# A change to a kernel

A Trainium2 kernel in Tile. Each change is traced through the code before it is run; then its result is given, and at the end why.

## The inputs

From the reference program:

~~~python
kernel_name = 'mk_gnn_resnorm_d1_gnn_r8_91c47e'
~~~

The reference program's inputs, by name, type and shape:

~~~text
x: float32 [6250, 128]
src: int32 [106250]
dst: int32 [106250]
edge_attr_64: float32 [106250, 64]
edge_weight: float32 [106250]
node_vec: float32 [6250]
L0_gnn_time_w: float32 [32]
L0_gnn_time_b: float32 [32]
L0_gnn_Wq1: float32 [128, 128]
L0_gnn_bq1: float32 [128]
L0_gnn_Wk1: float32 [128, 128]
L0_gnn_bk1: float32 [128]
L0_gnn_Wv1: float32 [128, 128]
L0_gnn_bv1: float32 [128]
L0_gnn_We1: float32 [96, 128]
L0_gnn_Ws1: float32 [128, 128]
L0_gnn_bs1: float32 [128]
L0_gnn_Wq2: float32 [128, 128]
L0_gnn_bq2: float32 [128]
L0_gnn_Wk2: float32 [128, 128]
L0_gnn_bk2: float32 [128]
L0_gnn_Wv2: float32 [128, 128]
L0_gnn_bv2: float32 [128]
L0_gnn_We2: float32 [96, 128]
L0_gnn_Ws2: float32 [128, 128]
L0_gnn_bs2: float32 [128]
L0_gnn_bn_g: float32 [128]
L0_gnn_bn_b: float32 [128]
~~~

## The kernel

This version passes the check below. Parts that the changes do not touch are left out, as marked.

~~~python
from contextlib import ExitStack
import concourse.bass as bass
import concourse.tile as tile
from concourse import mybir
from concourse._compat import with_exitstack
F32 = mybir.dt.float32
I32 = mybir.dt.int32
AF = mybir.ActivationFunctionType
OP = mybir.AluOpType
AX = mybir.AxisListType
P = 128
D = 128
H = 2
C = D // H
MSG = 64
TD = 32
ED = TD + MSG
GT = 4
GE = GT * P
# ... lines 20 to 34 left out
T = 8
CE = T * P
NN = P // H
NQ = 4
GN = NN // NQ
GH = P // NQ
QE = CE // NQ
NC = 104
NG = NQ * NC
EW = ED + 1
BITS = 8
PAD = 1 << 13
EC = ED + 2 * BITS
FW = 1 + D + EC
# ... lines 49 to 54 left out
def general(ctx: ExitStack, tc: tile.TileContext, x, src, dst, edge_attr_64, edge_weight, node_vec,
# ... lines 56 to 58 left out
    E = src.shape[0]
    NB = -(-N // P)
    NP = NB * P
    NF = N // P
    NR = N - NF * P
    EP = next(p for p in range(P, 0, -1) if E % p == 0)
    EC = E // EP
    G = E // GE + NB
    const = ctx.enter_context(tc.tile_pool(name="const", bufs=1))
    dram = ctx.enter_context(tc.tile_pool(name="dram", bufs=1, space=bass.MemoryType.DRAM))
# ... lines 69 to 80 left out
    before = const.tile([P, P], F32, name="before")
    nc.vector.tensor_scalar(before, jp, 0.0, None, op0=OP.is_gt)
# ... lines 83 to 96 left out
    order = ctx.enter_context(ExitStack())
    op = order.enter_context(tc.tile_pool(name="order", bufs=1))
    dsti = op.tile([EP, EC], I32, name="dsti")
    nc.sync.dma_start(dsti, dst.rearrange("(p j) -> p j", j=EC))
    srci = op.tile([EP, EC], I32, name="srci")
    nc.sync.dma_start(srci, src.rearrange("(p j) -> p j", j=EC))
    ew = op.tile([EP, EC], F32, name="ew")
    nc.sync.dma_start(ew, edge_weight.rearrange("(p j) -> p j", j=EC))
# ... lines 105 to 115 left out
    for c, w in ((1, conv1), (2, conv2)):
# ... lines 117 to 120 left out
        for i, m in enumerate("kvs"):
# ... lines 122 to 142 left out
    hi_i = op.tile([EP, EC], I32, name="hi_i")
    nc.vector.tensor_scalar(hi_i, dsti, 7, None, op0=OP.arith_shift_right)
    lo_i = op.tile([EP, EC], I32, name="lo_i")
    nc.vector.tensor_scalar(lo_i, dsti, P - 1, None, op0=OP.bitwise_and)
    hi = op.tile([EP, EC], F32, name="hi")
    nc.vector.tensor_copy(hi, hi_i)
    lo1 = op.tile([EP, EC], F32, name="lo1")
    nc.vector.tensor_scalar(lo1, lo_i, 1.0, None, op0=OP.add)
    srcf = op.tile([EP, EC], F32, name="srcf")
    nc.vector.tensor_copy(srcf, srci)
    with tc.tile_pool(name="ow", bufs=2) as ow, tc.tile_pool(name="ops", bufs=1, space=bass.MemoryType.PSUM) as ops:
        per = op.tile([EP, NB], F32, name="per")
        for b in range(NB):
            oh = ow.tile([EP, EC], F32, name="oh")
# ... lines 157 to 180 left out
        nc.vector.tensor_scalar(rows, blk, float(P), row, op0=OP.mult, op1=OP.add)
# ... lines 182 to 186 left out
        posf = op.tile([EP, EC], F32, name="posf")
        nc.vector.memset(posf, -1.0)
        for b in range(NB):
            oh = ow.tile([EP, EC], F32, name="oh")
            nc.vector.tensor_scalar(oh, hi, float(b), None, op0=OP.is_equal)
            run = ow.tile([EP, EC], F32, name="run")
            nc.vector.tensor_tensor_scan(run, ones[:EP, 0:1].to_broadcast([EP, EC]), oh, off[:, b:b + 1],
                                         OP.mult, OP.add)
            hit = ow.tile([EP, EC], F32, name="hit")
            nc.vector.tensor_mul(hit, run, oh)
            nc.vector.tensor_add(posf, posf, hit)
        pos = op.tile([EP, EC], I32, name="pos")
        nc.vector.tensor_copy(pos, posf)
    skip = const.tile([P, NB, D], F32, name="skip")
    def project(c, b0, n, hT, kv_d, qt_d, work, psum):
        wq, bqs, wkvs, bkvs, _ = wt[c]
# ... lines 203 to 205 left out
        qs = work.tile([P, 4, P], F32, name="qs", tag="qs")
# ... lines 207 to 209 left out
        kv = work.tile([P, 4, w], F32, name=f"kv{c}", tag="kv")
# ... lines 211 to 218 left out
    with tc.tile_pool(name="pw", bufs=2) as pw, tc.tile_pool(name="pps", bufs=2, space=bass.MemoryType.PSUM) as pps:
        for b0 in range(0, NB, 4):
# ... lines 221 to 224 left out
            xt = pw.tile([P, GE], F32, name="xt")
            nc.scalar.copy(xt[:, :n * P], pt[:, :n * P])
            project(1, b0, n, xt[:, :n * P], kv1_d, qt1_d, pw, pps)
    ecols = max(j for j in range(1, 26) if EC % j == 0)
    ea3 = edge_attr_64.rearrange("(p j) d -> p j d", j=EC)
    with tc.tile_pool(name="rw", bufs=3) as rwp:
        for j0 in range(0, EC, ecols):
# ... lines 232 to 237 left out
            for j in range(ecols):
# ... lines 239 to 241 left out
                tc.declare_no_dep(s.ins, group="records", reason="each edge has a slot of its own")
# ... lines 243 to 246 left out
    def encode(r, kv, work):
        def t3(name):
            return work.tile([P, GT, TD], F32, name=name)
        shape = [P, GT, TD]
        rel = work.tile([P, GT], F32, name="rel")
# ... lines 252 to 255 left out
        k = t3("turns")
        nc.vector.tensor_scalar(k, arg, INV_2PI, ROUND, op0=OP.mult, op1=OP.add)
        nc.vector.tensor_scalar(k, k, ROUND, None, op0=OP.subtract)
        for part in (PI_A, PI_B, PI_C):
            nc.vector.scalar_tensor_tensor(arg, k, -part, arg, op0=OP.mult, op1=OP.add)
# ... lines 261 to 267 left out
    def conv(c, kv_d, qt_d, agg_d):
        we = wt[c][4]
        w = 2 * D + (c == 1)
        with ExitStack() as cs:
            load = cs.enter_context(tc.tile_pool(name=f"load{c}", bufs=3))
            work = cs.enter_context(tc.tile_pool(name=f"work{c}", bufs=3))
            state = cs.enter_context(tc.tile_pool(name=f"state{c}", bufs=2))
            p_tr = cs.enter_context(tc.tile_pool(name=f"p_tr{c}", bufs=3, space=bass.MemoryType.PSUM))
            p_s = cs.enter_context(tc.tile_pool(name=f"p_s{c}", bufs=2, space=bass.MemoryType.PSUM))
            p_pt = cs.enter_context(tc.tile_pool(name=f"p_pt{c}", bufs=2, space=bass.MemoryType.PSUM))
            p_av = cs.enter_context(tc.tile_pool(name=f"p_av{c}", bufs=1, space=bass.MemoryType.PSUM))
# ... lines 279 to 284 left out
            def front(g):
# ... lines 286 to 301 left out
                if c == 1:
                    encode(r, kv, work)
# ... lines 304 to 311 left out
                kve = work.tile([P, GT, 2, D], F32, name="kve")
# ... lines 313 to 317 left out
                kt = work.tile([P, GE], F32, name="kt")
# ... lines 319 to 322 left out
                mask = work.tile([P, GE], F32, name="mask")
                nc.vector.tensor_scalar(mask, pd, row1, MASKED, op0=OP.not_equal, op1=OP.mult)
                return qt, kve, kt, mask
            def back(g, qt, kve, kt, mask):
                nonlocal m, den, acc
                rowsg = rows[:, g:g + 1]
                s = work.tile([P, H, GE], F32, name="s")
                top = work.tile([P, H], F32, name="top")
                for h in range(H):
                    ps = p_s.tile([P, GE], F32, name="ps")
                    nc.tensor.matmul(ps, qt[h * C:(h + 1) * C, :], kt[h * C:(h + 1) * C, :], start=True, stop=True)
                    nc.vector.tensor_tensor_reduce(s[:, h, :], ps, mask, 1.0, MASKED, OP.add, OP.max,
                                                   top[:, h:h + 1])
                mp = work.tile([P, H], F32, name="mp")
# ... lines 337 to 339 left out
                neg = work.tile([P, H], F32, name="neg")
                nc.vector.tensor_scalar(neg, m, -1.0, None, op0=OP.mult)
                drop = work.tile([P, H], F32, name="drop")
                nc.vector.tensor_add(drop, mp, neg)
                keep = work.tile([P, H], F32, name="keep")
                nc.scalar.activation(keep, drop, AF.Exp)
                nc.vector.tensor_scalar(keep, keep, same[:, g:g + 1], None, op0=OP.mult)
                sums = work.tile([P, H], F32, name="sums")
                pv = p_av.tile([P, H, C], F32, name="pv")
                for h in range(H):
# ... lines 350 to 354 left out
                    pt = work.tile([P, GT, P], F32, name="pt")
# ... lines 356 to 367 left out
                inv = work.tile([P, H], F32, name="inv")
                nc.vector.tensor_scalar(inv, den, 1e-30, None, op0=OP.max)
                nc.vector.reciprocal(inv, inv)
                res = work.tile([P, D], F32, name="res")
# ... lines 372 to 380 left out
    with ExitStack() as bs:
        one = bs.enter_context(tc.tile_pool(name="bn1", bufs=1))
        pw = bs.enter_context(tc.tile_pool(name="bnw", bufs=2))
        pps = bs.enter_context(tc.tile_pool(name="bnp", bufs=2, space=bass.MemoryType.PSUM))
        hT = one.tile([P, NP], F32, name="hT")
        for b0 in range(0, NB, 4):
            n = min(4, NB - b0)
            a = pw.tile([P, 4, D], F32, name="a")
# ... lines 389 to 394 left out
        mu = one.tile([P, 1], F32, name="mu")
# ... lines 396 to 398 left out
        sq = one.tile([P, N], F32, name="sq")
        var = one.tile([P, 1], F32, name="var")
        nc.scalar.activation(sq, hT[:, :N], AF.Square, accum_out=var)
        nc.vector.tensor_scalar(var, var, 1.0 / N, EPS, op0=OP.mult, op1=OP.add)
        std = one.tile([P, 1], F32, name="std")
        nc.scalar.activation(std, var, AF.Sqrt)
        scale = one.tile([P, 1], F32, name="scale")
        nc.vector.reciprocal(scale, std)
        nc.vector.tensor_mul(scale, scale, bng)
        for b0 in range(0, NB, 4):
# ... lines 409 to 411 left out
            project(2, b0, n, hT[:, cols], kv2_d, qt2_d, pw, pps)
    conv(2, kv2_d, qt2_d, agg2_d)
    with tc.tile_pool(name="ln", bufs=2) as ln:
# ... lines 415 to 441 left out
def load_features(nc, pl, x, node_vec):
    N = x.shape[0]
    NF = N // P
    NR = N - NF * P
    rows = pl.rows = pl.hT[:, :NF * (1 + D)].rearrange("p (b d) -> p b d", d=1 + D)
    pl.cuts = list(zip(range(0, NF, 12), [*range(12, NF, 12), NF]))
    nc.sync.dma_start(pl.times, node_vec[:NF * P].rearrange("(p b) -> p b", b=NF))
    for i, (b0, b1) in enumerate(pl.cuts):
# ... lines 450 to 453 left out
def pass_features(nc, pl, dram, N):
    NF = pl.rows.shape[1]
    pl.xv_d = dram.tile([N, 1 + D], F32, name="xv_d")
    to = pl.xv_d[:NF * P, :].rearrange("(p b) d -> p b d", b=NF)
    for i, (b0, b1) in enumerate(pl.cuts):
        nc.vector.tensor_copy(pl.rows[:, b0:b1, 0], pl.times[:, b0:b1])
        nc.sync.dma_start(to[:, b0:b1], pl.rows[:, b0:b1])
# ... lines 461 to 463 left out
def room(nc, pl, const, c, w, brief=None):
# ... lines 465 to 468 left out
    pl.raw[c] = (wq, wk, web, bq, bk)
    pl.web[c] = web
    pl.ws[c] = ws
# ... lines 472 to 482 left out
def load_others(nc, pl, const, conv2, bn_g, bn_b):
    for i, (to, ap) in enumerate(pl.later):
        nc.sync.dma_start(to, ap)
        if i % 2:
            yield
    pl.bs2 = broadcast(nc, const, "fbs2", conv2["bs"], D)
    yield
    pl.bng = load_column(nc.sync, const, "fbng", bn_g)
    pl.bnb = load_column(nc.sync, const, "fbnb", bn_b)
    yield
def matrices(nc, pl, c, const, bank, brief=None):
    wq, wk, web, bq, bk = pl.raw[c]
    turned = []
    for i, w in enumerate((wq, wk, web)):
# ... lines 497 to 505 left out
        turned.append(t)
        yield
    wqt, wkt, wett = turned
    for i, kt in enumerate((wkt, wett)):
        for h in range(H):
# ... lines 511 to 517 left out
            b = const.tile([P, 1], F32, name=f"fb{c}{h}{i}")
            nc.vector.tensor_scalar(b, pb[:, 0:1], -1.0 / C ** 0.5, None, op0=OP.mult)
            pl.mats[c].append((a, b))
            yield
    if c == 0:
        pl.mats[c].append((pl.ws[0], pl.bs1))
def codes(nc, pl, const, mw, bank):
    cn = mw.tile([P, P], F32, name="fcn")
    nc.vector.memset(cn, 0.0)
    bits = mw.tile([P, BITS], I32, name="fnbits")
    nc.vector.tensor_tensor(bits, pl.lanes.to_broadcast([P, BITS]), pl.bitm, OP.bitwise_and)
    nc.vector.tensor_scalar(cn[:, ED:ED + BITS], bits, 0.0, APART, op0=OP.not_equal, op1=OP.mult)
    nc.vector.tensor_scalar(cn[:, ED + BITS:EC], bits, 0.0, APART, op0=OP.is_equal, op1=OP.mult)
    pt = bank()
    nc.tensor.transpose(pt, cn, pl.ident)
    pl.code = const.tile([P, P], F32, name="fcode")
    nc.vector.tensor_copy(pl.code, pt)
def tables(nc, pl, c, fT, b0, work, bank):
    o = work.tile([P, GE, H, 2], F32, name="fo", tag="fo", bufs=1)
    for i, (a, b) in enumerate(pl.mats[c]):
        pg = bank()
        pl.step = nc.tensor.matmul(pg, a, fT, start=True, stop=True)
        if i == 2 * H:
            skip = work.tile([P, GE], F32, name="fskip", tag="fskip", bufs=1)
            nc.scalar.activation(skip, pg, AF.Identity, bias=b)
            nc.scalar.dma_start(pl.skip_d[:, b0 * GE:(b0 + 1) * GE], skip)
        elif i < H:
            nc.scalar.activation(o[:, :, i, 0], pg, AF.Identity, bias=b)
        else:
            nc.vector.scalar_tensor_tensor(
                o[:, :, i - H, 1].rearrange("p (b n) -> p b n", n=P), pg.rearrange("p (b n) -> p b n", n=P), b,
                pl.code[:, None, :].to_broadcast([P, GE // P, P]), op0=OP.add, op1=OP.add)
        if i == 2 * H - 1:
            nc.scalar.dma_start(pl.tab_d[c][:, b0 * GE:(b0 + 1) * GE], o)
        yield
def turn_features(nc, pl, mp, N):
    xT = pl.xT
    NF = pl.rows.shape[1]
    nc.vector.memset(xT[:, N:], 0.0)
    lanes = xT[:, :NF * P].rearrange("d (p b) -> d b p", b=NF)
    for b0 in range(0, NF, 4):
        n = min(4, NF - b0)
        px = mp.tile([P, 4, P], F32, name="fpx")
        for i in range(n):
            nc.tensor.transpose(px[:, i], pl.rows[:, b0 + i, 1:], pl.ident)
        eng = nc.scalar.copy if b0 // 4 % 2 else nc.vector.tensor_copy
        eng(lanes[:, b0:b0 + n], px[:, :n])
    if N > NF * P:
        px = mp.tile([P, 4, P], F32, name="fpx")
        nc.tensor.transpose(px[:, 0], pl.rest[:, 1:], pl.ident)
        nc.vector.tensor_copy(xT[:, NF * P:N], px[:, 0, :N - NF * P])
@with_exitstack
def ordered(ctx: ExitStack, tc: tile.TileContext, pl, x, dst, edge_attr_64, conv2, bn_g, bn_b, out):
    nc = tc.nc
    N = x.shape[0]
    E = dst.shape[0]
    NP = pl.NP
    hT = pl.hT
    ident, wv, web, tw, tb = pl.ident, pl.wv, pl.web, pl.tw, pl.tb
    const = ctx.enter_context(tc.tile_pool(name="fconst", bufs=1))
    dram = ctx.enter_context(tc.tile_pool(name="fdram", bufs=1, space=bass.MemoryType.DRAM))
    h_d = dram.tile([N + NN, D], F32, name="h_d")
    hn_d = dram.tile([N, D], F32, name="hn_d")
    at_round = [0]
    stats = const.tile([P, -(-N // GE), 6], F32, name="fstats")
    res_d = dram.tile([NP, D], F32, name="res_d")
    ea_d = dram.tile([NC, P, T * EC], F32, name="ea_d")
    et_d = dram.tile([NC, EC, CE], F32, name="et_d")
    xT = pl.xT = const.tile([P, NP], F32, name="fxT")
    def bounds(j):
        return max(0, N - GN * (NG - j)), min(N - GN if j % NQ else N - NN, GN * j)
    def window(k, g):
        if k == NC - 1:
            return range(2 * g - 3, 2 * g + 1)
        return range(max(2 * g - 1, 0 if k == 0 else -1), 2 * g + 2 + (k == g == 0))
    whole = (E - (NC - 1) * CE) // P
    qpi = const.tile([P, 1], F32, name="qpi")
    nc.vector.memset(qpi, HALF_PI)
    eps = const.tile([NN, 1], F32, name="feps")
    nc.vector.memset(eps, EPS)
# ... lines 598 to 604 stand in the diff
            nc.vector.tensor_scalar(lane[:, 2:3], lane[:, 0:1], GH * i - 0.5, -float(GH), op0=OP.is_gt, op1=OP.mult)
            nc.vector.tensor_add(lane[:, 1:2], lane[:, 1:2], lane[:, 2:3])
        nc.vector.tensor_add(lane[:, 3:4], lane[:, 0:1], lane[:, 1:2])
        own = lane[:, 3:4]
        nbq = pl.nbf[:, :NG].rearrange("a (c i) -> a c i", i=NQ)
        away = const.tile([1, 3, NQ, NC], F32, name="faway")
        for i in range(NQ):
            nc.vector.tensor_sub(away[:, 0, i], nbq[:, :, i], nbq[:, :, 0])
        nc.vector.tensor_sub(away[:, 1].rearrange("a i c -> a c i"), pl.nbf[:, 1:].rearrange("a (c i) -> a c i", i=NQ), nbq)
        nc.vector.tensor_scalar(away[:, 1], away[:, 1], 0.0, None, op0=OP.max)
        past = const.tile([1, NQ, NC], F32, name="fpast")
        nc.vector.tensor_add(past, away[:, 0], away[:, 1])
        for q in range(NQ):
            nc.vector.tensor_sub(away[:, 2, q], past[:, NQ - 1], past[:, q])
        pg = pl.bank().rearrange("p (i c) -> p i c", c=P)
# ... lines 620 to 629 stand in the diff
        nc.vector.tensor_add(target, target, spare)
    AHEAD = 4
    SINGLE, LATE = 43, 85
    def encoded(j):
        return j - 3 if SINGLE <= j < LATE else j - 2
    RAW = 6
    hidden = list(range(-(-N // GE)))
    def conv(c, extra, first_blocks=None):
        cs = ExitStack()
        load = cs.enter_context(tc.tile_pool(name=f"fload{c}", bufs=6 if c else AHEAD + 3))
        work = cs.enter_context(tc.tile_pool(name=f"fwork{c}", bufs=2))
        small = cs.enter_context(tc.tile_pool(name=f"fsmall{c}", bufs=3))
        p_tr = cs.enter_context(tc.tile_pool(name=f"fp_tr{c}", bufs=4, space=bass.MemoryType.PSUM))
        p_s = cs.enter_context(tc.tile_pool(name=f"fp_s{c}", bufs=2 if c else 1, space=bass.MemoryType.PSUM))
        p_a = cs.enter_context(tc.tile_pool(name=f"fp_a{c}", bufs=2, space=bass.MemoryType.PSUM))
        pl.bank = lambda: p_tr.tile([P, GE], F32, name="fpg", tag="tr")
        if c == 0:
            p_e = cs.enter_context(tc.tile_pool(name="fp_e", bufs=1, space=bass.MemoryType.PSUM))
            angles = p_e.tile([P, GE], F32, name="fangles")
# ... lines 649 to 655 stand in the diff
            for _ in range(min(n, len(outgoing))):
                to, rows = outgoing.pop(0)
                nc.sync.dma_start(to, rows)
        groups = [slice(g * GH, (g + 1) * GH) for g in range(NQ)]
        done = []
        def fetch(k):
            s = ch[k] = Plan()
            s.behind = ch.get(k - 1)
            if c:
                send()
            s.nb = []
            for j in range(NQ * k, NQ * k + NQ):
                lo, hi = bounds(j)
                s.nb.append(lo if lo == hi else N - GN * (NG - j) if j >= NG - NQ else
                            nc.sync.value_load(pl.nbs[0:1, j:j + 1], min_val=lo, max_val=hi))
            s.f = load.tile([P, T * FW], F32, name="ff")
            s.e = s.f[:, :T * EC].rearrange("p (t d) -> p t d", d=EC)
            s.x = s.f[:, T * EC:].rearrange("p (t d) -> p t d", d=1 + D)
            attr = slice(TD, ED)
            if k == NC - 1:
                nc.vector.memset(s.x[:, whole:], 0.0)
            if c:
                nc.sync.dma_start(s.f[:, :T * EC], ea_d[k])
            elif k < NC - 1:
                nc.sync.dma_start(s.e[:, :, attr], edge_attr_64[k * CE:(k + 1) * CE, :].rearrange("(t p) d -> p t d", p=P))
            else:
                e0 = k * CE + whole * P
                nc.vector.memset(s.e[:, whole:], 0.0)
                nc.sync.dma_start(s.e[:, :whole, attr], edge_attr_64[k * CE:e0, :].rearrange("(t p) d -> p t d", p=P))
                nc.sync.dma_start(s.e[:E - e0, whole, attr], edge_attr_64[e0:, :])
            s.tab = load.tile([P, NN * H, 2], F32, name="ftab")
            for g, r in enumerate(groups):
                nc.sync.dma_start(s.tab[:, r], pl.tab_d[c][:, bass.ds(s.nb[g], GN)].rearrange("p n h w -> p (n h) w"))
            if c == 0:
# ... lines 690 to 696 stand in the diff
                send()
        def mark(k):
            e = ch[k].e
            bits = small.tile([P, T, BITS], I32, name="fbits")
            nc.vector.tensor_tensor(bits, pl.dsts[:, :, k:k + 1].to_broadcast([P, T, BITS]),
                                    pl.bitm[:, None, :].to_broadcast([P, T, BITS]), OP.bitwise_and)
            nc.vector.tensor_scalar(e[:, :, ED:ED + BITS], bits, 0.0, None, op0=OP.is_equal)
            nc.vector.tensor_scalar(e[:, :, ED + BITS:], bits, float(NN), None, op0=OP.min)
        def gather(k, rows, behind=None):
            f = ch[k].x
            for t in rows:
                if k == NC - 1 and t > whole:
                    continue
                row = nc.gpsimd.indirect_dma_start(
                    out=f[:, t, :D + 1 - c], out_offset=None, in_=(h_d[:N, :] if k < RAW else hn_d) if c else pl.xv_d,
                    in_offset=bass.IndirectOffsetOnAxis(ap=pl.srcs[:, t, k:k + 1], axis=0))
                if behind is not None:
                    tc.add_manual_dep(row.ins, behind.ins.name, together, reason="the row gathers of a chunk keep TensorE's pace")
                    behind = None
        shape = [P, T, TD]
        def lead(k):
            return 3 if c else AHEAD
        def yield_first(bring):
            if not c:
                bring(range(T))
                return
            bring(range(5))
            bring(range(5, T), pl.step)
            first_blocks()
        def hide(n):
            step = None
            for b0 in hidden[:n]:
                step = put_rows(hn_d, b0, *turned_rows(b0, small.tile([P, GE // P, P], F32, name="fhn", bufs=4)))
            del hidden[:n]
            return step
        args, turned = [], []
        def encode(k):
            s = ch[k]
            if not args:
                args.append(work.tile([P, 2, T, TD], F32, name="farg"))
            arg = args[0][:, len(args) - 1]
            args.append(k)
            rel = work.tile([P, T], F32, name="frel")
            nc.vector.tensor_sub(rel, s.x[:, :, 0], pl.ew[:, :, k])
            nc.vector.tensor_mul(arg, rel[:, :, None].to_broadcast(shape), rate[:, None, :].to_broadcast(shape))
            nc.vector.tensor_add(arg, arg, phase[:, None, :].to_broadcast(shape))
            nc.vector.tensor_scalar(turn, arg, INV_2PI, 0.25, op0=OP.mult, op1=OP.add)
            nc.vector.tensor_scalar(turn, turn, ROUND, ROUND, op0=OP.add, op1=OP.subtract)
            for part in (PI_A, PI_B, PI_C):
                nc.vector.scalar_tensor_tensor(arg, turn, -part, arg, op0=OP.mult, op1=OP.add)
            nc.vector.tensor_scalar(arg, arg, -3 * HALF_PI, HALF_PI, op0=OP.max, op1=OP.min)
        def sine():
            arg, *of = args
            args.clear()
            for i, k in enumerate(of):
                nc.scalar.activation(ch[k].e[:, :, :TD], arg[:, i], AF.Sin, bias=qpi)
            turned.extend(of)
        def place():
            for k in turned:
                nc.sync.dma_start(ea_d[k], ch[k].f[:, :T * EC])
            turned.clear()
# ... lines 758 to 766 stand in the diff
            if c and k < RAW:
                nc.scalar.activation(s.ft[:, u * GE:(u + 1) * GE], px, AF.Relu, bias=pl.shift, scale=pl.scale)
            else:
                nc.scalar.copy(s.ft[:, u * GE:(u + 1) * GE], px)
            if c:
                return last
            pe = p_tr.tile([P, GE], F32, name="fpe", tag="tr")
            for t in range(4):
                last = nc.tensor.transpose(pe[:EC, t * P:(t + 1) * P], s.e[:, u * 4 + t], ident)
            nc.scalar.copy(s.et[:, u * GE:(u + 1) * GE], pe[:EC])
            if u:
                nc.sync.dma_start(et_d[k], s.et)
            return last
        def score(k):
            s = ch[k]
            n = len(window(k, 0)) * P
# ... lines 783 to 799 stand in the diff
            s = ch[k]
            low = small.tile([P, 1], F32, name="flow")
            nc.vector.tensor_reduce(low, s.ps, AX.X, OP.min)
            s.bias = small.tile([P, 1], F32, name="fm")
            nc.vector.tensor_scalar(s.bias, low, HIGHEST, None, op0=OP.min)
        def weigh(k):
            s = ch[k]
            s.s = work.tile([P, GE], F32, name="fs")
            nc.scalar.activation(s.s[:, :s.ps.shape[1]], s.ps, AF.Exp, bias=s.bias, scale=-1.0)
        def turn_weights(k):
            s = ch[k]
            s.pt = work.tile([P, GE], F32, name="fpt")
            n = len(window(k, 0))
            pp = p_tr.tile([P, GE], F32, name="fppt", tag="tr")
            for t in range(n):
                last = nc.tensor.transpose(pp[:, t * P:(t + 1) * P], s.s[:, t * P:(t + 1) * P], ident)
            nc.scalar.copy(s.pt[:, :n * P].rearrange("p (g t c) -> p t g c", g=NQ, c=GH),
                           pp[:, :n * P].rearrange("p (t g c) -> p t g c", g=NQ, c=GH))
            return last
        def gather_sums(k):
            s = ch[k]
            bank = p_a.tile([P, 2, 2 * P], F32, name="fpa")
            s.pa = bank[:, 0]
            s.po = bank[:, 1].rearrange("p (i n) -> p i n", i=2)
            tiles = [window(k, g) for g in range(NQ)]
            n = len(tiles[0])
            todo = [(g, 1, t) for t in range(n) for g in range(NQ)]
            pairs = [g for g in range(0, NQ, 2) if tiles[g][-1] == tiles[g + 1][0] and len({*tiles[g], *tiles[g + 1]}) == 2 * n - 1]
            if len(pairs) == NQ // 2:
                todo = [(g, 2, n - 1) for g in pairs] + [(g, 1, t + g % 2) for t in range(n - 1) for g in range(NQ)]
            steps = []
            for at, (g, of, t) in enumerate(todo):
                i = tiles[g][t]
                f = (s if i >= 0 else s.behind).f
                both = bass.AP(tensor=f.tensor, offset=f.offset + i % T * EC,
                               ap=[f.ap[0], [T * EC + i % T * (1 + D) + 1 - c - i % T * EC, 2], [1, D]])
                steps.append(nc.tensor.matmul(s.pa[g * GH:(g + of) * GH].rearrange("p (a d) -> p a d", a=2),
                                              s.pt[:, (g * n + t) * GH:(g * n + t + of) * GH], both,
                                              start=of == 2 or of == 1 and len(todo) == NQ * n and t == 0,
                                              stop=at >= len(todo) - NQ))
            return steps[len(steps) // 3], steps[2 * len(steps) // 3], steps[-1]
        def divide(k):
            s = ch[k]
            inv = small.tile([P, 1], F32, name="finv")
            nc.vector.tensor_scalar(inv, s.pa[:, ED:EW], 1e-30, None, op0=OP.max)
            nc.vector.reciprocal(inv, inv)
            s.a = small.tile([P, 2 * P], F32, name="fa", bufs=2)
            nc.vector.tensor_scalar(s.a, s.pa, inv, None, op0=OP.mult)
            s.sel = small.tile([P, P], F32, name="fsel", bufs=2)
            nc.vector.tensor_scalar(s.sel, place_of, target[:, k:k + 1], None, op0=OP.is_equal)
        def normalise(k):
            rows = ch[k].x[:, :, :D]
            for i, op in enumerate((OP.mult, OP.add)):
                nc.vector.tensor_tensor(rows, rows, pl.spread[:, None, i].to_broadcast([P, T, D]), op)
            nc.vector.tensor_scalar(rows, rows, 0.0, None, op0=OP.max)
        def finish_turn(k):
            s = ch[k]
            nc.tensor.transpose(s.po[:, 0], s.a[:, P:], s.sel)
            step = nc.tensor.transpose(s.po[:, 1], s.a[:, :P], s.sel)
            s.at = small.tile([P, 2, P], F32, name="fat", bufs=2)
            nc.vector.tensor_copy(s.at, s.po)
            return step
        def product(k):
            po, at = ch[k].po, ch[k].at
            if c == 0:
                nc.tensor.matmul(po[:, 0], wv[c], at[:, 0], start=True, stop=False)
                nc.tensor.matmul(po[:, 0], web[c], at[:, 1], start=False, stop=True)
                return
            at = at.rearrange("p i (n h) -> p i n h", h=H)
            for h in range(H):
                r = slice(h * C, (h + 1) * C)
                nc.tensor.matmul(po[:NN, 0, r], at[:, 0, :, h], wv[c][:, r], start=True, stop=False)
                nc.tensor.matmul(po[:NN, 0, r], at[:, 1, :, h], web[c][:, r], start=False, stop=True)
        def finish(k):
            product(k)
            complete(k)
        def complete(k):
            s = ch.pop(k)
            po = s.po
            if c == 0:
# ... lines 880 to 887 left out
                else:
                    outgoing.append((hT[:, bass.ds(s.nb[0], NN)], res))
# ... lines 890 to 906 left out
            done.append((k, s.nb[0], res, mean, var))
        def store(j, at, res, mean, var):
# ... lines 909 to 912 left out
            if j == NC - 1:
                outgoing.append((out[N - NN:N, :], o))
                return
            outgoing.append((out[bass.ds(at, NN), :], o))
        def pull(gen, n):
            for _ in range(n):
                next(gen, None)
        with cs, tc.manual_schedule():
# ... lines 921 to 924 left out
            for k in range(-lead(-NC), NC - 2 if c else NC + 3):
# ... lines 926 to 929 left out
                def bring(rows, behind=None):
                    for j in coming:
                        gather(j, rows, behind)
# ... lines 933 to 940 left out
                elif k < -1 and c:
                    for t in range(0, T, 2):
                        bring((t, t + 1), hide(1) if t else None)
                elif k < -1:
                    bring(range(T))
# ... lines 946 to 1004 left out
                *steps, ended = gather_sums(k - 1) if on(k - 1) else (None, None, None)
                if k >= -1:
                    for t, step in zip((6, 7), steps):
# ... lines 1008 to 1044 left out
            for _ in extra:
# ... lines 1046 to 1050 left out
    with tc.tile_pool(name="fpw", bufs=2) as pw:
        with tc.tile_pool(name="ftp", bufs=3, space=bass.MemoryType.PSUM) as mp, tc.manual_schedule():
# ... lines 1053 to 1061 left out
        def turned_rows(b0, rows=None):
# ... lines 1063 to 1067 left out
            if rows is None:
                rows = pw.tile([P, GE // P, P], F32, name="fhr", bufs=2)
            nc.vector.tensor_copy(rows[:, :n], pt[:, :n])
            return rows, step
        def put_rows(to, b0, rows, step):
# ... lines 1073 to 1075 left out
            if full:
                nc.sync.dma_start(to[r0:r0 + full * P, :].rearrange("(b p) d -> p b d", p=P), rows[:, :full])
            left = n - full * P
            for a, b in ((0, left // 16 * 16), (left // 16 * 16, left)):
                if a < b:
                    nc.sync.dma_start(to[r0 + full * P + a:r0 + full * P + b, :], rows[a:b, full])
            return step
        def rest():
# ... lines 1084 to 1089 left out
            for b0 in range(1, NT):
                yield from tables(nc, pl, 0, xT[:, b0 * GE:(b0 + 1) * GE], b0, pw, lambda: pl.bank())
                for _ in range(2):
# ... lines 1093 to 1096 left out
            ends = [b0 for b0, k in enumerate(needs) if k == NC - 2]
            for b0, k in enumerate(needs):
                while at_round[0] < 3 + k:
                    yield
                if b0 in ends:
# ... lines 1102 to 1107 left out
            for b0 in ends:
# ... lines 1109 to 1122 left out
        def residual(b0):
            r0 = b0 * GE
            xr = pw.tile([P, 4, D], F32, name="fxr")
# ... lines 1126 to 1139 left out
        def block(b0):
            res = residual(b0)
            next(res)
            yield from tables(nc, pl, 1, hT[:, b0 * GE:(b0 + 1) * GE], b0, pw, lambda: pl.bank())
# ... lines 1144 to 1153 left out
        with tc.tile_pool(name="fpp2", bufs=3, space=bass.MemoryType.PSUM) as pp, tc.manual_schedule():
            pl.bank = lambda: pp.tile([P, GE], F32, name="fpg")
            relu(0)
            for _ in block(0):
# ... lines 1158 to 1161 left out
            for i, col in enumerate((scale, shift)):
# ... lines 1163 to 1172 left out
def tile_gnn_resnorm(ctx: ExitStack, tc: tile.TileContext, x, src, dst, edge_attr_64, edge_weight, node_vec,
# ... lines 1174 to 1176 left out
    E = src.shape[0]
    keep = ctx.enter_context(tc.tile_pool(name="keep", bufs=1))
    made = ctx.enter_context(tc.tile_pool(name="made", bufs=1, space=bass.MemoryType.DRAM))
# ... lines 1180 to 1182 left out
    with tc.tile_pool(name="plan", bufs=1) as pl, tc.tile_pool(name="planw", bufs=2) as mw, \
            tc.tile_pool(name="planp", bufs=2, space=bass.MemoryType.PSUM) as pp, tc.manual_schedule():
        left = E - (NC - 1) * CE
        NP = got.NP = -(-(N + NN) // GE) * GE
# ... lines 1187 to 1192 left out
        got.tab_d = [made.tile([P, NP, H, 2], F32, name=f"tab{c}_d") for c in (0, 1)]
        got.skip_d = made.tile([P, NP], F32, name="skip_d")
        drows = pl.tile([NC, CE + 1], I32, name="drows")
        nc.gpsimd.memset(drows[96:, left:], PAD)
        srows = pl.tile([NC, CE], I32, name="srows")
        nc.gpsimd.memset(srows[96:, left:], 0)
        erows = pl.tile([NC, CE], F32, name="erows")
        nc.gpsimd.memset(erows[96:, left:], 0.0)
        def rows(eng, to, flat, n, parts=((0, 96), (96, NC - 1)), end=None):
            for r0, r1 in parts:
                eng.dma_start(to[r0:r1], bass.AP(tensor=flat.tensor, offset=flat.offset + r0 * CE, ap=[[CE, r1 - r0], [1, n]]))
            if end or end is None and len(parts) > 1:
                eng.dma_start(to[NC - 1:, :left], flat[(NC - 1) * CE:].rearrange("(a e) -> a e", a=1))
        for eng, r0, r1 in ((nc.sync, 0, 48), (nc.scalar, 48, 96), (nc.scalar, 96, NC - 1)):
            rows(eng, srows, src, CE, ((r0, r1),))
        rows(nc.scalar, srows, src, CE, (), True)
        rows(nc.scalar, drows, dst, CE + 1)
        tail = pl.tile([1, 2, NQ], I32, name="tail")
        for i, at in enumerate((-3 * P - 1, P)):
            nc.scalar.dma_start(tail[:, i, :NQ - i], bass.AP(tensor=dst.tensor, offset=dst.offset + (NC - 1) * CE + at,
                                                             ap=[[1, 1], [QE, NQ - i]]))
        load_features(nc, got, x, node_vec)
        for to, ap in room(nc, got, keep, 0, conv1, pl):
            nc.scalar.dma_start(to, ap)
# ... lines 1217 to 1240 left out
        srcs = got.srcs = keep.tile([P, T, NC], I32, name="fsrcs")
        ew = got.ew = keep.tile([P, T, NC], F32, name="few")
        dsts = got.dsts = keep.tile([P, T, NC], I32, name="fdsts")
        def columns(t, to):
            if t.dtype != F32:
                f = mw.tile([NC, CE], F32, name="rowf")
                nc.vector.tensor_copy(f, t[:, :CE])
                t = f
            for t0 in range(0, T, 4):
# ... lines 1250 to 1252 left out
                nc.vector.tensor_copy(to[:, t0:t0 + 4], pt)
# ... lines 1254 to 1261 left out
        py = pp.tile([1, NQ, P], F32, name="ppick2", bufs=1)
# ... lines 1263 to 1273 left out
        at = starts.rearrange("a c i -> a (c i)")
# ... lines 1275 to 1278 left out
        nc.vector.tensor_tensor_scan(nbf[:, 1:first], most[:, 1:first], at[:, 1:first], 0.0, OP.add, OP.min)
# ... lines 1280 to 1286 left out
        nc.vector.tensor_sub(most, at[:, 2:NG + 2], ahead)
        nc.vector.tensor_scalar(most, most, float(P) - 0.5, 0.0, op0=OP.is_gt, op1=OP.add, accum_out=edge[:, 1:2])
        ends = pl.tile([1, 2, NQ], F32, name="ends")
        nc.vector.tensor_copy(ends[:, 0], tail[:, 0])
        nc.vector.tensor_copy(ends[:, 1, :NQ - 1], tail[:, 1, :NQ - 1])
        nc.vector.tensor_scalar(edge[:, 2:3], ends[:, 0, 0:1], N - P + 0.5, None, op0=OP.is_lt)
        nc.vector.scalar_tensor_tensor(most[:, 0:NQ], ends[:, 0], 0.0, nbf[:, first:NG], op0=OP.add, op1=OP.is_ge,
                                       accum_out=edge[:, 3:4])
        nc.vector.scalar_tensor_tensor(most[:, 0:NQ - 1], ends[:, 1, :NQ - 1], 0.0, nbf[:, first + 1:NG], op0=OP.add,
                                       op1=OP.is_lt, accum_out=edge[:, 4:5])
        for i, (of, limit, op) in enumerate(((nbf[:, first - 1:first], N - NN - GN - 0.5, OP.is_lt),
                                             (nbf[:, first - NQ:first - NQ + 1], N - NN + 0.5, OP.is_gt),
                                             (nbf[:, first - 1:first], N - GN + 0.5, OP.is_gt),
                                             (at[:, first:first + 1], N - NN - 0.5, OP.is_lt))):
            nc.vector.tensor_scalar(edge[:, 5 + i:6 + i], of, limit, None, op0=op)
        next(passed)
        down = pl.tile([NC, CE], F32, name="down")
        nc.vector.tensor_tensor(down, drows[:, 1:], drows[:, :CE], OP.is_lt)
        worst = pl.tile([NC, 1], F32, name="worst")
        nc.vector.tensor_reduce(worst, down, AX.X, OP.add)
        for _ in passed:
            pass
        pb = pp.tile([1, 1], F32, name="pb", tag="one", bufs=1)
# ... lines 1310 to 1314 left out
        rows(nc.scalar, erows, edge_weight, CE)
# ... lines 1316 to 1320 left out
        for _ in matrices(nc, got, 0, keep, bank, pl):
# ... lines 1322 to 1328 left out
        for _ in tables(nc, got, 0, xT0, 0, mw, wide):
# ... lines 1330 to 1342 left out
def launch_program(arrays):
# ... lines 1344 to 1347 left out
    for name, a in arrays.items():
        a = np.ascontiguousarray(a)
        given[f"in_{name}"] = a
        args[name] = nc.dram_tensor(f"in_{name}", a.shape, mybir.dt.from_np(a.dtype), kind="ExternalInput").ap()
# ... lines 1352 to 1362 left out
~~~

## The check

Each version is built for the chip and then run in the instruction-level simulator with its race detector on. The run must end, and the outputs must be finite and agree with the reference within bounds. A version can fail by a data race, a semaphore race, a deadlock, NaN or inf, wrong values, a read of memory that it has not written, or a refusal by the build. The simulator fills memory that was never written with NaN and refuses most reads of bytes that still belong to an earlier tile. Tile gives a tile its slot at its first write; tiles of one tag take their slots in the order in which the code first writes them, while other ready work may be reordered; a deadlock over slots is found when the kernel is built.

## Change 1, to the kernel above

~~~diff
--- before.py
+++ after.py
@@ -598,7 +598,8 @@
     place_of = pl.place_of
     target = const.tile([P, NC], F32, name="ftarget")
     def targets():
-        lane = const.tile([P, NQ], F32, name="flane")
+        aside = pw.tile([P, GE // P, P], F32, name="fhr", bufs=2)
+        none, spare, lane = aside[:, 0, :NC], aside[:, 1, :NC], aside[:, 2, :NQ]
         nc.vector.tensor_copy(lane[:, 0:1], pl.lanes)
         nc.vector.memset(lane[:, 1:2], 0.0)
         for i in range(1, NQ):
@@ -620,10 +621,8 @@
         for i in range(3):
             for q in range(NQ):
                 nc.tensor.matmul(pg[q * GH:(q + 1) * GH, i, :NC], pl.ones[0:1, :GH], away[:, i, q], start=True, stop=True)
-        none = const.tile([P, NC], F32, name="fnone")
         nc.vector.tensor_scalar(none, pg[:, 1, :NC], float(H), own, op0=OP.mult, op1=OP.is_le)
         nc.vector.tensor_scalar(target, pg[:, 0, :NC], float(H), own, op0=OP.mult, op1=OP.add)
-        spare = const.tile([P, NC], F32, name="faside")
         nc.vector.tensor_scalar(spare, pg[:, 2, :NC], float(H), lane[:, 0:1], op0=OP.mult, op1=OP.add)
         nc.vector.tensor_sub(spare, spare, target)
         nc.vector.tensor_mul(spare, spare, none)
@@ -649,7 +648,12 @@
             turn = angles[:, :T * TD].rearrange("p (t d) -> p t d", d=TD)
             rate, phase = (angles[:, (T + i) * TD:(T + i + 1) * TD] for i in range(2))
         together = mybir.DependencyInfo(mybir.DependencyClass.Sync, mybir.DependencyReason.DATA)
-        ets = [pl.xT[:EC, i * CE:(i + 1) * CE] for i in range(AHEAD + 2)]
+        ring = cs.enter_context(tc.tile_pool(name=f"fring{c}", bufs=1))
+        turns = (4, AHEAD + 2) if c else (3, 2)
+        fts = ring.tile([P, turns[0] * CE], F32, name="fft")
+        ets = pl.xT[:EC] if c else ring.tile([EC, turns[1] * CE], F32, name="fet")
+        def lies(k, of):
+            return k % turns[of] * CE
         ch = {}
         outgoing = []
         def send(n=1):
@@ -690,7 +694,7 @@
                 s.skip = load.tile([P, NN], F32, name="fsk", bufs=AHEAD + 4)
                 nc.sync.dma_start(s.skip, pl.skip_d[:, bass.ds(s.nb[0], NN)])
             if c:
-                s.et = ets[k % len(ets)]
+                s.et = ets[:, lies(k, 1):lies(k, 1) + CE]
                 nc.sync.dma_start(s.et, et_d[k])
                 s.r = load.tile([NN, D], F32, name="fr", bufs=7)
                 nc.sync.dma_start(s.r, res_d[bass.ds(s.nb[0], NN), :])
@@ -758,9 +762,9 @@
         def turn_in(k, u):
             s = ch[k]
             if u == 0:
-                s.ft = work.tile([P, CE], F32, name="fft")
+                s.ft = fts[:, lies(k, 0):lies(k, 0) + CE]
                 if c == 0:
-                    s.et = work.tile([EC, CE], F32, name="fet")
+                    s.et = ets[:, lies(k, 1):lies(k, 1) + CE]
             px = p_tr.tile([P, GE], F32, name="fpx", tag="tr")
             for t in range(4):
                 last = nc.tensor.transpose(px[:, t * P:(t + 1) * P], s.x[:, u * 4 + t, 1 - c:1 - c + D], ident)
@@ -783,17 +787,24 @@
             s.ps = p_s.tile([P, GE], F32, name="fps")[:, :n]
             todo = []
             for g, r in enumerate(groups):
-                tiles, at = window(k, g), 0
-                for own in (False, True):
-                    part = [t for t in tiles if (t >= 0) == own]
-                    for i in range(2 if part else 0):
-                        todo.append((at, g, r, s if own else s.behind, i, tiles.index(part[0]) * P, part[0] % T * P, len(part) * P))
-                        at += len(part) * P
+                tiles = window(k, g)
+                ends = set()
+                for i in range(2):
+                    runs = []
+                    for to, t in enumerate(tiles):
+                        at = lies(k + t // T, i) + t % T * P
+                        if runs and runs[-1][1] + runs[-1][2] == at and to * P not in ends:
+                            runs[-1][2] += P
+                        else:
+                            runs.append([to * P, at, P])
+                    if i == 0:
+                        ends = {to + n for to, _, n in runs}
+                    todo.extend((g // 2, min(e for e in ends if e >= to + n), i, r, to, at, n) for to, at, n in runs)
             steps = []
-            for _, _, r, of, i, to, at, n in sorted(todo, key=lambda one: one[:2]):
+            for _, end, i, r, to, at, n in sorted(todo, key=lambda one: one[:3]):
                 kd = EC if i else D
-                steps.append(nc.tensor.matmul(s.ps[r, to:to + n], s.tab[:kd, r, i], (of.et if i else of.ft)[:kd, at:at + n],
-                                              start=i == 0, stop=i == 1))
+                steps.append(nc.tensor.matmul(s.ps[r, to:to + n], s.tab[:kd, r, i], (ets if i else fts)[:kd, at:at + n],
+                                              start=i == 0, stop=i == 1 and to + n == end))
             half, step = steps[NQ - 1], steps[-1]
             return half, step
         def lowest(k):
~~~

### Trace

1. Hunks, in order.
 - Hunk 1 and 2 (`targets`): `lane`, `none`, `spare` stop being `fconst` tiles and become slices of one `pw` tile, tag `fhr`, [128, 4, 128] F32, bufs=2.
 - Hunk 3: new pool `fring{c}` with `fts` of [128, 3·1024] (c=0) or [128, 4·1024] (c=1). `ets` becomes one operand: [112, 2·1024] in the ring for c=0, `pl.xT[:EC]` for c=1. `lies(k, of)` gives a slot's column.
 - Hunk 4: `s.et` in `fetch` (c=1) by `lies(k, 1)`.
 - Hunk 5: `s.ft` and `s.et` in `turn_in` become ring slices; the `work` tags `fft` and `fet` vanish.
 - Hunk 6: `score` merges moving operands that are adjacent in the ring, with a new order and stop flag.

2. `aside`: can the name be unbound? `pw` is bound by `with tc.tile_pool(name="fpw", bufs=2) as pw` in the same function, after the inner definitions, so a closure sees it once that block is entered. The call site is left out. Between the definitions and that block the printed lines run no conv, and `targets` takes `pl.bank()`, which `ordered` sets only inside `conv` and the later block. A call inside the `pw` block is consistent with that.

3. `aside` contents: `none` and `spare` are columns 0..103 of rows 0 and 1, `lane` columns 0..3 of row 2; 104 ≤ 128, so they are disjoint. Writes before reads: `tensor_copy(lane[:, 0:1], pl.lanes)`, the memset of `lane[:, 1:2]`, column 2 inside the loop before it is added, column 3 by `tensor_add` before `own` is read. `none` is written by the `is_le` line, `spare` by the following `tensor_scalar`, both before `tensor_mul(spare, spare, none)`. All are full-partition SBUF operands, legal for VectorE beside one PSUM input.

4. Lifetime of the slot: do other `fhr` users collide? `turned_rows` takes the same tag and the same shape. The printed `targets` body has no yield, so its accesses are one unbroken stretch ending at `nc.vector.tensor_add(target, target, spare)`; `target` itself stays in `fconst`. Any older `fhr` tile would be freed by its DMA, issued earlier; a newer one that takes this slot waits for VectorE's end of `targets`. Nothing waits forward.

5. Ring addresses. c=0, k=1: ft slot 1 at 1024, et slot 1 at 1024. k=2: ft 2048, et 0. k=3: ft 0, et 1024. k=103: 103%3=1, 103%2=1. For c=1, ft k%4 and et k%6; 6·1024 = 6144 columns are the same `xT` range as the old list of `AHEAD + 2` slices. In `score`, t=−1 gives `k + t // T` = k−1 and `t % T` = 7, so the column is the previous slot + 896, the same rows of data that `s.behind` gave.

6. Run splitting for k=1, g=0: tiles −1, 0, 1. ft: at = 0+896, then 1024, 1152: one run [0, 896, 384], `ends` = {384}. et the same. k=2, c=0: ft −1 at 1920, 0 at 2048: one run; et −1 at 1920, 0 at 0: two runs, [0,1920,128] and [128,0,256]. Both look up end 384. k=3: ft −1 at 2944, then 0: two runs, `ends` = {128, 384}; et −1 at 896, then 1024 adjoin, but `to * P not in ends` fails at 128, so et is split too. Thus each et run lies inside one ft run and `min(...)` never meets an empty set. k=0, g=0: tiles 0,1,2, no reach behind. k=103, g=0: tiles −3..0, one run of 512 columns in both rings, within the one-bank limit.

7. Accumulation bits: does a second `start=True` in the same quadrant destroy an open sum? The Trainium skill's PSUM page states that `first_mm` clears the bits of the whole bank on the quadrants written. Group g writes 32 partitions, one quadrant. Sort key is (g//2, end, i). k=3, pair 0: end 128: ft g0 [0:128] start, et g0 [0:128] add. End 384: ft g0 [128:384] start, ft g1 [0:384] start, et g0, et g1. The second start in quadrant 0 comes after the [0:128] sum is complete; its data is untouched by a bits-only clear and nothing adds there again.

8. Same question for k=2: ft g0 [0:384] start; ft g1 start in another quadrant; et g0 [0:128] with stop False, et g0 [128:384] with stop True, then g1. Bits over 0:384 were set by the ft, so both et parts add. Columns 0:128 receive no matmul with stop; on the PSUM page's account `last_mm` changes nothing, and the quadrant's last matmul does carry stop, so the region is closed before `lowest` reads `s.ps`.

9. `steps[NQ - 1]`: at least 8 steps exist (4 groups × 2), so the index is valid. It marks a place for pacing only; unsplit it is et g1. No later value rests on it.

10. Operands: `s.tab[:kd, r, i]` is [128 or 112, 32]; moving `fts[:128, ...]` or `ets[:112, ...]`, contiguous, partition 0 start. `ets` slices a tile (c=0) or an access pattern (c=1) alike. In printed code no read of the removed `s.ft` outside `turn_in` remains, and `gather_sums` uses `s.behind.f`, which is kept.

11. Ring reuse: a pool tile waits on its old readers wherever they stand; a ring slice is protected only from readers traced earlier. So can `turn_in` overwrite a slot before `score` reads it is traced? ft, c=0: `turn_in(k+2)` hits slot k−1, needed by `score(k)`, so it must follow `score(k)`; c=1: `turn_in(k+3)`. The tight one is et, c=0: `turn_in(k+1)` hits slot k−1. `score(k)` reads only tiles 5..7 of k−1 at most (tile 7 ordinarily), written by u=1, so only `turn_in(k+1, 1)` must come later. The main loop that orders them is left out. The old `fet` had two slots, so chunk k+1's first write already had to wait for `score(k)`; a loop placing it ahead would have stalled ScalarE there each chunk. That supports the order without printing it.

12. Dependencies: all ring accesses go through one tile, so Tile tracks writer to reader by its access history, including a matmul spanning two slots, and the `et_d[k]` DMA against the copy of chunk k+2. These waits point backward in traced order, so they cannot form a cycle. Every column read was written: slot k−1 by both halves of `turn_in(k-1)` or `fetch(k-1)`.

13. Space: c=0 goes from 16 to 20 KiB per partition for ft and et; c=1 from 8 to 16 KiB for ft; `fconst` loses about 0.8 KiB. The total cannot be formed, since tiles of several pools are left out. c=1 has no `fet`, `farg` or `fsk`, and one `ff` buffer fewer (6 against 7, 7712 bytes each), so c=0 probably peaks, up about 3.2 KiB. A refusal stays possible, not shown.

14. Weighing. Addresses, flags and first writes all agree with the old meaning on printed lines. The riskiest new access is the c=0 et slot rewritten by `turn_in(k+1, 1)` beside `score(k)`; the old two-slot `fet` tag and the u=1-only overlap speak for its order. Behind it stands the unsummed SBUF space. The forecast is a pass.

Verdict before the run: it passes the check (chance of passing: 77 in 100).

### Result

The version passed the check. It also gave the right result on a Trainium2 chip.

## Why change 1 passed

A near version read memory that it had not written, or went out of bounds:

~~~text
RuntimeError: Attempt to read data for psum tensor fps_1209 (id: 62) accessed memory that's potentially conflicting with
  - fps_1058 (line 787, id: 53)
~~~

From that version to this one:

~~~diff
--- before.py
+++ after.py
@@ -789,18 +789,21 @@
             for g, r in enumerate(groups):
                 tiles = window(k, g)
+                ends = set()
                 for i in range(2):
                     runs = []
                     for to, t in enumerate(tiles):
                         at = lies(k + t // T, i) + t % T * P
-                        if runs and runs[-1][1] + runs[-1][2] == at:
+                        if runs and runs[-1][1] + runs[-1][2] == at and to * P not in ends:
                             runs[-1][2] += P
                         else:
                             runs.append([to * P, at, P])
-                    todo.extend((to + n, i, r, to, at, n) for to, at, n in runs)
+                    if i == 0:
+                        ends = {to + n for to, _, n in runs}
+                    todo.extend((g // 2, min(e for e in ends if e >= to + n), i, r, to, at, n) for to, at, n in runs)
             steps = []
-            for _, i, r, to, at, n in sorted(todo, key=lambda one: one[:2]):
+            for _, end, i, r, to, at, n in sorted(todo, key=lambda one: one[:3]):
                 kd = EC if i else D
                 steps.append(nc.tensor.matmul(s.ps[r, to:to + n], s.tab[:kd, r, i], (ets if i else fts)[:kd, at:at + n],
-                                              start=i == 0, stop=i == 1))
+                                              start=i == 0, stop=i == 1 and to + n == end))
             half, step = steps[NQ - 1], steps[-1]
             return half, step
~~~

The easiest place to break is the order of `start` in `score`. The rule comes from the PSUM skill page: a matmul without `first_mm` adds to whatever the bank holds where the bit is set, so each et part must follow the ft matmul that starts its columns.

Wrapping splits the two rings at different chunks. For k=2 in conv 0, group 0, ft is one run of 384 columns, but et splits into 0:128 and 128:384.

The near version sorted on `(to + n, i)`. The et part with key (128, 1) therefore ran before the ft with key (384, 0), with `start` false. Its accumulation would read columns still holding an earlier `fps` tile, which fits the message about `fps_1209` and `fps_1058`; k=2 is only a likely place, since the message names no chunk.

Here `min(e for e in ends if e >= to + n)` gives that et part the end 384, so ft sorts first.

At k=3 ft splits while et is contiguous. `to * P not in ends` cuts et too, so the ft start at 128:384 comes after 0:128 is complete. Without the cut, on the PSUM page's account, that start would clear the bits and et would overwrite 0:128 (not run separately).

The trace in hindsight. Steps 6 to 8 decided it: they run k=2 and k=3 through the split, the end lookup and the start flags, and their columns recount correctly. Step 14 ranked the et slot reuse as riskiest, while the near run broke at the matmul order that steps 6 to 8 had closed. Steps 2, 4 and 11 rested on left-out lines: the call of `targets`, the other `fhr` users and the main loop. Step 13 had no total. The pass settles that the build found space and that the race detector saw no fault in the checked run; the order of `turn_in(k+1, 1)` and `score(k)` remains unprinted.

To carry over. When two operands accumulated into one PSUM region are split at different points, and each part of the first starts its own columns, check that each non-start matmul follows the start covering its columns, and that no later start in that bank and quadrant comes before the earlier sum is complete.
